# A change to a kernel

A Trainium2 kernel in Tile. Each change is traced through the code before it is run; then its result is given, and at the end why.

## The inputs

From the reference program:

~~~python
kernel_name = 'mk_adj_preln_d2_adj_512_c6f238'
~~~

The reference program's inputs, by name, type and shape:

~~~text
x: float32 [64, 256, 512]
adj: bool [64, 256, 256]
L0_gnn_map_w: float32 [512, 512]
L0_gnn_map_b: float32 [512]
L0_gnn_q_w: float32 [512, 512]
L0_gnn_q_b: float32 [512]
L0_gnn_k_w: float32 [512, 512]
L0_gnn_k_b: float32 [512]
L0_gnn_gcn_map_w: float32 [512, 512]
L0_gnn_gcn_map_b: float32 [512]
L0_gnn_gcn_W: float32 [64, 64]
L1_gnn_Wq: float32 [512, 256]
L1_gnn_Wk: float32 [512, 256]
L1_gnn_Wv: float32 [512, 256]
L1_gnn_Wo: float32 [256, 512]
L1_gnn_bo: float32 [512]
~~~

## The kernel

This version passes the check below. Parts that the changes do not touch are left out, as marked.

~~~python
from contextlib import ExitStack
import concourse.bass as bass
import concourse.tile as tile
from concourse import mybir
from concourse.masks import make_identity
from concourse._compat import with_exitstack
F32 = mybir.dt.float32
BF16 = mybir.dt.bfloat16
I32 = mybir.dt.int32
U8 = mybir.dt.uint8
U16 = mybir.dt.uint16
AF = mybir.ActivationFunctionType
ALU = mybir.AluOpType
AX = mybir.AxisListType
BIG = 2.0 ** 100
LN_EPS = 1e-5
COS_EPS = 1e-8
THRESHOLD = 0.1
SUM_MAX = 2.0 ** 60
class Weights:
    BLOCKS = ((0, 0), (1, 0), (1, 1), (0, 1))
    def __init__(self, nc, const, a):
        P, D, DH = 128, a["x"].shape[2], 64
        self.nc, self.const, self.a = nc, const, a
        self.ident = const.tile([P, P], F32, name="ident")
        make_identity(nc, self.ident)
        self.gb = const.tile([P, D // P], F32, name="gb")
        nc.gpsimd.dma_start(out=self.gb, in_=a["gcn_map_b"].rearrange("(c p) -> p c", p=P))
        self.below = const.tile([P, 1], F32, name="below")
        nc.vector.memset(self.below, -THRESHOLD)
        self.ones = const.tile([P, DH], F32, name="ones")
        nc.vector.memset(self.ones, 1.0)
        self.blk32 = const.tile([P, 32], F32, name="blk32")
# ... lines 34 to 36 left out
        self.two = const.tile([P, 2, 32], F32, name="two")
# ... lines 38 to 40 left out
        self.wc = const.tile([P, 7, D // P // 2, D // 2], F32, name="wc")
        self.bc = const.tile([P, D], F32, name="bc")
    def load_w(self, key, name):
        ap = self.a[key]
        t = self.const.tile([128, ap.shape[0] // 128, ap.shape[1]], F32, name=name)
        self.nc.sync.dma_start(out=t, in_=ap.rearrange("(c p) f -> p c f", p=128))
        return t
    def load_seven(self, keys, name, queues=1):
        aps = [self.a[k] for k in (keys if isinstance(keys, tuple) else (keys, keys))]
        half = aps[0].shape[0] // 2
        width = aps[0].shape[1] if isinstance(keys, tuple) else aps[0].shape[1] // 2
        t = self.const.tile([128, 7, half // 128, width], F32, name=name)
        for n, (i, j) in enumerate(self.BLOCKS):
            f = 0 if isinstance(keys, tuple) else j * width
            block = aps[j][i * half:(i + 1) * half, f:f + width]
            queue = (self.nc.sync, self.nc.scalar)[n % queues]
            queue.dma_start(out=t[:, n], in_=block.rearrange("(c p) f -> p c f", p=128))
        return t
    def finish_seven(self, t):
        sub = self.nc.vector.tensor_sub
        sub(t[:, 5], t[:, 2], t[:, 3])
        sub(t[:, 3], t[:, 3], t[:, 0])
        sub(t[:, 4], t[:, 2], t[:, 3])
        sub(t[:, 6], t[:, 1], t[:, 4])
    def load_b(self, key, name):
        ap = self.a[key]
        t = self.const.tile([128, ap.shape[0] // 128], F32, name=name)
        self.nc.gpsimd.dma_start(out=t, in_=ap.rearrange("(c p) -> p c", p=128))
        return t
    def load_map(self):
        self.wm, self.bm = self.load_seven("map_wT", "wm", 2), self.load_b("map_b", "bm")
    def load_scores(self):
        self.wq, self.bq = self.load_seven("q_wT", "wq"), self.load_b("q_b", "bq")
        self.wk, self.bk = self.load_seven("k_wT", "wk"), self.load_b("k_b", "bk")
    def load_rest(self):
        self.wv1 = self.load_seven("Wv", "wv1")
        self.wqk1 = self.load_seven(("Wq", "Wk"), "wqk1")
        self.wo1 = self.load_w("Wo", "wo1")
        bo = self.a["bo"]
        self.bo_b = self.const.tile([128, bo.shape[0]], F32, name="bo_b")
        self.nc.sync.dma_start(out=self.bo_b, in_=bass.AP(tensor=bo.tensor, offset=bo.offset,
                                                            ap=[[0, 128], [1, bo.shape[0]]]))
    def load_folded(self, gws):
        gw = self.a["gcn_map_w"].rearrange("(c p) f -> p c f", p=128)
        for k, t in enumerate(gws):
            self.nc.sync.dma_start(out=t, in_=gw[:, 2 * k:2 * k + 2, :])
    def load_twice(self, gt):
        self.nc.vector.memset(gt, 0.0)
        for j in range(2):
            self.nc.gpsimd.dma_start(out=gt[j * 64:(j + 1) * 64, j * 64:(j + 1) * 64], in_=self.a["gcn_WT"])
    def fold(self, gws, gt, bank, put, cs):
        nc, P = self.nc, 128
        NKC = self.gb.shape[1]
        for c in cs:
            p = bank(f"p_wc{c}", [P, NKC * P])
            for k in range(NKC):
                nc.tensor.matmul(p[:, k * P:(k + 1) * P], gws[k // 2][:, k % 2, c * P:(c + 1) * P], gt,
                                 start=True, stop=True)
            put(c, p)
    def spread_bias(self, gbb):
        self.nc.vector.tensor_copy(gbb, self.gb[:, :, None].to_broadcast([128, self.gb.shape[1], 128]))
    def fold_bias(self, gbb, gt, bank):
        nc, P = self.nc, 128
        NKC = self.gb.shape[1]
        p = bank("p_bc", [P, NKC * P])
        for k in range(NKC):
            nc.tensor.matmul(p[:, k * P:(k + 1) * P], gbb[:, k, :], gt, start=True, stop=True)
        nc.scalar.copy(self.bc, p)
    def put_seven(self, c, p):
        i, k = divmod(c, self.wc.shape[2])
        half = self.wc.shape[3]
        for j in range(2):
            self.nc.scalar.copy(self.wc[:, self.BLOCKS.index((i, j)), k, :], p[:, j * half:(j + 1) * half])
@with_exitstack
def fast_path(ctx, tc, a, w, chk, out):
    nc = tc.nc
    x, adj = a["x"], a["adj"]
    B, S, D = x.shape
    P, DH = 128, 64
    H0, NKC = D // DH, D // P
    INNER = a["Wq"].shape[1]
    H1, NIC = INNER // DH, INNER // P
    NT = S // P
    SCALE = DH ** -0.5
    io = ctx.enter_context(tc.tile_pool(name="io", bufs=4))
    sb2 = ctx.enter_context(tc.tile_pool(name="sb2", bufs=2))
    sb1 = ctx.enter_context(tc.tile_pool(name="sb1", bufs=1))
    small = ctx.enter_context(tc.tile_pool(name="small", bufs=4))
    dram = ctx.enter_context(tc.tile_pool(name="dram", bufs=2, space=bass.MemoryType.DRAM))
    ring = ctx.enter_context(tc.tile_pool(name="ring", bufs=8, space=bass.MemoryType.PSUM))
# ... lines 131 to 133 left out
    def bank(name, shape=(P, 2, S), dtype=F32):
        return ring.tile(list(shape), dtype, tag="bank", name=name)
    class Graph:
        pass
    def load(i):
        g = Graph()
        g.i, g.e, g.d, g.far = i, {}, {}, {}
        g.xs = io.tile([P, NT, D], F32, tag="xs", name=f"xs{i}")
        nc.sync.dma_start(out=g.xs, in_=x_t[i])
        g.ad = io.tile([P, NT, S], U8, tag="ad", name=f"ad{i}", bufs=3)
        nc.sync.dma_start(out=g.ad, in_=adj_t[i])
        return g
    def moments(g, tag):
        st = small.tile([P, NT, 6], F32, tag="st", name=f"st{tag}", bufs=2)
        g.mv = small.tile([P, NT, 2], F32, tag="mv", name=f"mv{tag}")
        for t in range(NT):
            nc.vector.bn_stats(st[:, t, :], g.xs[:, t, :])
            nc.vector.bn_aggr(g.mv[:, t, :], st[:, t, :])
        g.rs = small.tile([P, NT], F32, tag="rs", name=f"rs{tag}")
        nc.vector.tensor_scalar_add(g.rs, g.mv[:, :, 1], LN_EPS)
    def deviations(g):
        nc.scalar.activation(g.rs, g.rs, AF.Sqrt)
        nc.vector.reciprocal(g.rs, g.rs)
    def normalized(g, tag):
        g.xn = []
        for t in range(NT):
            xn = sb2.tile([P, D], F32, tag="xn", name=f"xn{tag}_{t}")
            nc.vector.tensor_scalar(xn, g.xs[:, t, :], g.mv[:, t, 0:1], g.rs[:, t:t + 1],
                                    op0=ALU.subtract, op1=ALU.mult)
            g.xn.append(xn)
    def turned(g, tag, home):
        hT = sb1.tile([P, NKC, S], F32, tag=home, name=f"hT{tag}")
        for t, xn in enumerate(g.xn):
            p = bank(f"p_t{tag}_{t}", [P, NKC, P])
            for c in range(NKC):
                nc.tensor.transpose(p[:, c, :], xn[:, c * P:(c + 1) * P], w.ident)
            nc.scalar.activation(hT[:, :, t * P:(t + 1) * P], p, AF.Relu)
        return hT
    def below_zero(g):
        g.less = small.tile([P, NT], F32, tag="less", name=f"less{g.i}", bufs=2)
        nc.vector.tensor_scalar_mul(g.less, g.mv[:, :, 0], -1.0)
    def shifts(g, tag):
        g.shift = small.tile([P, NT], F32, tag="shift", name=f"shift{tag}")
        for t in range(NT):
            nc.scalar.activation(g.shift[:, t:t + 1], g.less[:, t:t + 1], AF.Copy, scale=g.rs[:, t:t + 1])
        g.flat = sb1.tile([P, NT, 2, D], U16, tag="kT", name=f"flat{tag}")
        g.turn = sb1.tile([P, 2, NKC, S], U16, tag="nT", name=f"turn{tag}")
    def scaled(g, tag, t):
        g.xn = sb2.tile([P, D], F32, tag="xn", name=f"xn{tag}_{t}")
        nc.scalar.activation(g.xn, g.xs[:, t, :], AF.Relu, bias=g.shift[:, t:t + 1], scale=g.rs[:, t:t + 1])
    def sent(g, t):
        bits = g.xn.bitcast(U16).rearrange("p (d k) -> p k d", k=2)
        for k in range(2):
            nc.scalar.copy(g.flat[:, t, k, :], bits[:, k, :])
            nc.sync.dma_start_transpose(out=g.turn[:, k, :, t * P:(t + 1) * P], in_=g.flat[:, t, k, :])
    def joined(g, tag):
        g.hT = sb1.tile([P, NKC, S], F32, tag="hT", name=f"hT{tag}")
        g.bits = g.hT.bitcast(U16).rearrange("p c (q k) -> p k c q", k=2)
    def join(g, k):
        nc.scalar.copy(g.bits[:, k], g.turn[:, k])
    HC = NKC // 2
    def left_factors(src, tag, name, between=lambda: None):
        a = [src[:, HC * k:HC * (k + 1), t * P:(t + 1) * P] for t in range(2) for k in range(2)]
        ss = sb1.tile([P, 4, HC, P], F32, tag=tag, name=f"{tag}{name}")
        nc.gpsimd.tensor_add(ss[:, 0], a[2], a[3])
        nc.gpsimd.tensor_sub(ss[:, 1], ss[:, 0], a[0])
        between()
        nc.gpsimd.tensor_sub(ss[:, 2], a[0], a[2])
        nc.gpsimd.tensor_sub(ss[:, 3], a[1], ss[:, 1])
        return a + [ss[:, k] for k in range(4)]
    def seven_products(left, wt, bias, dst, name, tokens_first=False):
        a11, a12, a21, a22, s1, s2, s3, s4 = left
        opened = set()
        def product(p, region, block, src):
            for c in range(HC):
                if tokens_first:
                    nc.tensor.matmul(region, src[:, c, :], wt[:, block, c, :],
                                     start=p not in opened, stop=True, skip_group_check=True)
                    opened.add(p)
                    continue
                for f in range(HC):
                    nc.tensor.matmul(region[:, f, :], wt[:, block, c, f * P:(f + 1) * P], src[:, c, :],
                                     start=p not in opened, stop=True, skip_group_check=True)
                    opened.add(p)
        shape = [P, HC * P] if tokens_first else [P, HC, P]
        def biased(region, features, what):
            t = sb2.tile(shape, F32, tag=f"u{what}", name=f"u{what}{name}")
            if bias is None:
                nc.scalar.copy(t, region)
                return t
            if tokens_first:
                nc.vector.tensor_add(t, region, bias[:, features * HC * P:(features + 1) * HC * P])
                return t
            for f in range(HC):
                m = HC * features + f
                nc.scalar.activation(t[:, f, :], region[:, f, :], AF.Identity, bias=bias[:, m:m + 1])
            return t
        def out(tokens, features, x, y):
            if tokens_first:
                d = dst[:, tokens, HC * P * features:HC * P * (features + 1)]
            else:
                d = dst[:, HC * features:HC * (features + 1), tokens * P:(tokens + 1) * P]
            nc.vector.tensor_add(d, x, y)
        p24 = bank(f"{name}_24", [P, 2] + shape[1:])
        product("24", p24[:, 0], 1, a12)
        if tokens_first:
            yield
        product("24", p24[:, 1], 6, a22)
        p2 = biased(p24[:, 0], 0, 2)
        p4 = biased(p24[:, 1], 0, 4)
        yield
        pz = bank(f"{name}_z", shape)
        product("z", pz, 0, a11)
        out(0, 0, pz, p2)
        p53 = bank(f"{name}_53", [P, 2] + shape[1:])
        product("53", p53[:, 0], 3, s1)
        product("53", p53[:, 1], 2, s4)
        p5 = biased(p53[:, 0], 1, 5)
        yield
        product("z", pz, 4, s2)
        u4 = sb1.tile(shape, F32, tag="uu", name=f"uu{name}")
        nc.vector.tensor_add(u4, pz, p5)
        out(0, 1, p53[:, 1], u4)
        yield
        product("z", pz, 5, s3)
        out(1, 1, pz, p5)
        out(1, 0, pz, p4)
        yield
    def both_homes(i):
        return sb1.tile([P, NT, S], F32, tag="v", name=f"homes{i}")
    def edges(g, home=None):
        adb = (both_homes(g.i) if home is None else home)[:, 1, :].bitcast(BF16).rearrange("p (t q) -> p t q", q=S)
        nc.gpsimd.tensor_scalar(adb, g.ad, -1.0, 1.0, op0=ALU.mult, op1=ALU.add)
        g.keep = small.tile([P, NT], F32, tag="keep", name=f"keep{g.i}")
        nc.gpsimd.tensor_copy(g.keep, adb[:, :, 0])
        g.mask = sb2.tile([P, NT, S], BF16, tag="mask", name=f"mask{g.i}", bufs=3)
        for t in range(NT):
            nc.sync.dma_start_transpose(out=g.mask[:, :, t * P:(t + 1) * P], in_=adb[:, t, :])
    def mapped(g):
        g.mT = sb1.tile([P, NKC, S], F32, tag="mT", name=f"mT{g.i}")
        return seven_products(g.left_h, w.wm, w.bm, g.mT, f"p_m{g.i}")
    def squares(g):
        g.sq = sb1.tile([P, NKC, S], F32, tag="wide", name=f"sq{g.i}")
        for n in range(2):
            c = slice(2 * n, 2 * n + 2)
            nc.scalar.activation(g.sq[:, c, :], g.mT[:, c, :], AF.Square)
    def halved(g, between=lambda: None):
        g.left_m = left_factors(g.mT, "sm", g.i, between)
    def messages(g):
        g.sem = sb2.tile([P, NT, D], F32, tag="sem", name=f"sem{g.i}")
        return seven_products(g.left_h, w.wc, w.bc, g.sem, f"p_s{g.i}", tokens_first=True)
    def norms(g):
        p = bank(f"p_n{g.i}", [P, S])
        for c in range(NKC):
            nc.tensor.matmul(p[32 * c:32 * (c + 1), :], w.blk32, g.sq[:, c, :], start=True, stop=True)
        return p
    def lengths(g, p):
        g.rn = sb1.tile([P, S], F32, tag="rn", name=f"rn{g.i}")
        nc.vector.tensor_scalar_max(g.rn, p, COS_EPS * COS_EPS)
    def sent_by_head(rows, step, name):
        n = P // step
        by = dram.tile([n // 2, 2, S], F32, tag=f"by{step}", name=f"by_{name}")
        nc.sync.dma_start(out=by.rearrange("c s q -> (c s) q"), in_=rows[::step, :])
        return by
    def by_head(by, dst):
        for s in range(2):
            nc.sync.dma_start(out=dst[s * DH:(s + 1) * DH],
                              in_=by[None, :, s, :].to_broadcast([DH, by.shape[0], S]))
    def spread(g):
        g.nT = sb1.tile([P, NKC, S], F32, tag="nT", name=f"nT{g.i}")
        by_head(sent_by_head(g.rn, 16, f"rn{g.i}"), g.nT)
    def units(g):
        nc.vector.tensor_mul(g.nT, g.nT, g.mT)
    def queries(g):
        g.qT = sb1.tile([P, NKC, S], F32, tag="qT", name=f"qT{g.i}")
        return seven_products(g.left_m, w.wq, w.bq, g.qT, f"p_q{g.i}")
    def keys(g):
        g.kT = sb1.tile([P, NKC, S], F32, tag="kT", name=f"kT{g.i}")
        return seven_products(g.left_m, w.wk, w.bk, g.kT, f"p_k{g.i}")
    def products(rows, cols, c, name):
        ps = [bank(f"{name}_{s}", [P, NT, S]) for s in range(2)]
        for j in range(NT):
            for s in range(2):
                h = slice(s * DH, (s + 1) * DH)
                nc.tensor.matmul(ps[s][:, j, :], rows[h, c, j * P:(j + 1) * P], cols[h, c, :], start=True, stop=True)
        return ps
    def exps(ps, name):
        e = sb2.tile([P, 2, NT * S], F32, tag="e", name=f"e{name}", bufs=6)
        for s, p in enumerate(ps):
            nc.scalar.activation(e[:, s, :], p.rearrange("p j q -> p (j q)"), AF.Exp, scale=SCALE)
        return e
    def masked(e, mask, edges):
        m = mask.rearrange("p j q -> p (j q)")[:, None, :].to_broadcast([P, 2, NT * S])
        if edges:
            nc.vector.scalar_tensor_tensor(e, m, 0.5, e, op0=ALU.is_lt, op1=ALU.mult)
        else:
            nc.vector.tensor_mul(e, e, m)
    def halves(e, name):
        d = sb2.tile([P, 2, S], F32, tag="d", name=f"d{name}", bufs=6)
        nc.gpsimd.tensor_add(d, e[:, :, :S], e[:, :, S:])
        return d
    def weighed(av, n, vs, q, h0):
        for j in range(NT):
            for s in range(2):
                nc.tensor.matmul(av[s * DH:(s + 1) * DH, n, :], vs[:, j, (h0 + s) * DH:(h0 + s + 1) * DH],
                                 q[:, s, j * S:(j + 1) * S], start=(j == 0), stop=(j == NT - 1))
    def cosines(g, c):
        ps = [bank(f"co{g.i}_{c}_{s}", [P, NT, S]) for s in range(2)]
        for j in range(NT):
            for s in range(2):
                h = slice(s * DH, (s + 1) * DH)
                nc.tensor.matmul(ps[s][:, j, j * P:], g.nT[h, c, j * P:(j + 1) * P], g.nT[h, c, j * P:],
                                 start=(j == 0), stop=True, skip_group_check=True)
        return ps
    def far_off(g, c, co):
        up = sb2.tile([P, 2, P], BF16, tag="up", name=f"up{g.i}_{c}", bufs=4)
        for s, p in enumerate(co):
            nc.scalar.activation(up[:, s, :], p[:, 0, P:], AF.Relu, bias=w.below)
            for lo, hi in ((0, S), (S + P, 2 * S)):
                e = g.e[c][:, s, lo:hi]
                nc.vector.scalar_tensor_tensor(e, p.rearrange("p j q -> p (j q)")[:, lo:hi], THRESHOLD, e,
                                               op0=ALU.is_gt, op1=ALU.mult)
        g.far[c] = sb2.tile([P, 2, P], BF16, tag="far", name=f"far{g.i}_{c}", bufs=4)
        nc.sync.dma_start_transpose(out=g.far[c], in_=up.rearrange("p s q -> p (s q)"))
    def far_added(g, c, half):
        nc.gpsimd.tensor_add(g.d[c], g.d[c], g.e[c][:, :, half * S:(half + 1) * S])
    def far_back(g, c):
        e = g.e[c][:, :, S:S + P]
        nc.vector.scalar_tensor_tensor(e, g.far[c], 0.0, e, op0=ALU.is_gt, op1=ALU.mult)
    def values(g, n):
        av = bank(f"av{g.i}_{n}")
        for c in (2 * n, 2 * n + 1):
            weighed(av, c - 2 * n, g.sem, g.e[c], 2 * c)
        return av
    def unsigned(g, n, av):
        nc.scalar.activation(g.avs[:, 2 * n:2 * n + 2, :], av, AF.Relu)
    def heads_sent(g, n, av):
        bits = av.bitcast(U16).rearrange("p c (q k) -> p k c q", k=2)
        if n == 0:
            g.heads = sb1.tile([P, 2, NKC, NT, P], U16, tag="sh", name=f"heads{g.i}")
        for k in range(2):
            flat = g.avs[:, 2 * n + k, :].bitcast(U16)
            nc.scalar.copy(flat.rearrange("p (c q) -> p c q", q=S), bits[:, k])
            nc.sync.dma_start_transpose(out=g.heads[:, k, 2 * n:2 * n + 2].rearrange("p c t f -> p (c t) f"), in_=flat)
    def heads_joined(g, n):
        bits = g.sem.bitcast(U16).rearrange("p t (c f k) -> p k c t f", k=2, f=P)
        c = slice(2 * n, 2 * n + 2)
        for k in range(2):
            nc.scalar.copy(bits[:, k, c], g.heads[:, k, c])
    def sums(g, parts, name):
        sm = bank(f"{name}{g.i}", [P, S])
        summed(sm, parts, range(NKC))
        return sm
    def summed(sm, parts, cs):
        for c in cs:
            ps = parts(c)
            for j, part in enumerate(ps):
                for s in range(2):
                    n, k = divmod(2 * c + s, 4)
                    nc.tensor.matmul(sm[32 * k:32 * (k + 1), :], w.two[:, n, :], part[:, s, :],
                                     start=(n == 0 and j == 0), stop=(n == 1 and j == len(ps) - 1))
    def total(g, sm):
        g.homes = both_homes(g.i)
        g.sms = g.homes[:, 0, :]
        nc.scalar.activation(g.sms, sm, AF.Copy, accum_out=chk[:, g.i, 0:1])
    def both(e):
        return [e[:, :, m * S:(m + 1) * S] for m in range(NT)]
    def sums_back(g):
        rt = bank(f"rt{g.i}", [P, NT, P])
        for t in range(NT):
            nc.tensor.transpose(rt[:, t, :], g.sms[:, t * P:(t + 1) * P], w.ident)
        r = small.tile([P, NT, 2, 4], F32, tag="r", name=f"r{g.i}", bufs=1)
        nc.vector.reciprocal(r, rt.rearrange("p t (k n) -> p t n k", n=32)[:, :, :2, :])
        rc = small.tile([P, NT, 2, 4], F32, tag="rc", name=f"rc{g.i}", bufs=1)
        nc.scalar.activation(rc, r, AF.Copy, accum_out=chk[:, g.i, 1:2])
        g.rk = small.tile([P, NT, H0], F32, tag="rk", name=f"rk{g.i}", bufs=1)
        for t in range(NT):
            nc.vector.tensor_scalar_mul(g.rk[:, t, :], r[:, t].rearrange("p n k -> p (n k)"), g.keep[:, t:t + 1])
    def heads_added(g, t):
        o = sb2.tile([P, H0, DH], F32, tag="xn", name=f"o{g.i}_{t}")
        nc.vector.scalar_tensor_tensor(o, g.sem[:, t, :].rearrange("p (h d) -> p h d", d=DH), 0.0,
                                       g.rk[:, t, :, None].to_broadcast([P, H0, DH]), op0=ALU.max, op1=ALU.mult)
        nc.vector.tensor_add(g.xs[:, t, :], g.xs[:, t, :], o.rearrange("p h d -> p (h d)"))
    def heads_back(g):
        for t in range(NT):
            p = bank(f"p_l{g.i}_{t}", [P, NKC, P])
            for c in range(NKC):
                nc.tensor.transpose(p[:, c, :], g.avs[:, c, t * P:(t + 1) * P], w.ident)
            o = sb2.tile([P, H0, DH], F32, tag="xn", name=f"o{g.i}_{t}")
            nc.vector.tensor_mul(o, p.rearrange("p c (h d) -> p (c h) d", d=DH),
                                 g.rk[:, t, :, None].to_broadcast([P, H0, DH]))
            nc.gpsimd.tensor_add(g.xs[:, t, :], g.xs[:, t, :], o.rearrange("p h d -> p (h d)"))
    def queries_keys1(g):
        g.left = left_factors(g.h1T, "sh", f"1_{g.i}")
        qk = sb1.tile([P, 2 * NIC, S], F32, tag="qk1", name=f"qk1_{g.i}")
        g.q1T, g.k1T = qk[:, :NIC, :], qk[:, NIC:, :]
        return seven_products(g.left, w.wqk1, None, qk, f"p_qk1{g.i}")
    def values_in(g):
        a11, a12, a21, a22, s1, s2, s3, s4 = g.left
        HI = INNER // 2
        g.v = sb1.tile([P, NT, INNER], F32, tag="v", name=f"v{g.i}")
        opened = set()
        def product(p, region, block, src):
            for c in range(HC):
                nc.tensor.matmul(region, src[:, c, :], w.wv1[:, block, c, :], start=p not in opened, stop=True,
                                 skip_group_check=True)
                opened.add(p)
        def copied(region, what):
            t = sb2.tile([P, HI], F32, tag=f"u{what}", name=f"u{what}v{g.i}")
            nc.scalar.copy(t, region)
            return t
        def out(t, f, x, y):
            nc.vector.tensor_add(g.v[:, t, HI * f:HI * (f + 1)], x, y)
        p24 = bank(f"p_v{g.i}_24", [P, 2, HI])
        product("24", p24[:, 0], 1, a12)
        p2 = copied(p24[:, 0], 2)
        yield
        pz = bank(f"p_v{g.i}_z", [P, HI])
        product("z", pz, 0, a11)
        out(0, 0, pz, p2)
        p53 = bank(f"p_v{g.i}_53", [P, 2, HI])
        product("53", p53[:, 0], 3, s1)
        p5 = copied(p53[:, 0], 5)
        yield
        product("z", pz, 4, s2)
        u4 = sb1.tile([P, HI], F32, tag="uu", name=f"uuv{g.i}")
        nc.vector.tensor_add(u4, pz, p5)
        product("53", p53[:, 1], 2, s4)
        yield
        product("z", pz, 5, s3)
        product("24", p24[:, 1], 6, a22)
        p4 = copied(p24[:, 1], 4)
        out(0, 1, p53[:, 1], u4)
        out(1, 1, pz, p5)
        out(1, 0, pz, p4)
        yield
    def values1(b):
        av = bank(f"av1_{b.i}")
        for c in range(NIC):
            weighed(av, c, b.v, b.e1[c], 2 * c)
        return av
    def own(b, home):
        own = sb1.tile([P, 2, NIC, S], F32, tag=home, name=f"own{b.i}")
        b.avs1, b.z = own[:, 0], own[:, 1]
    def sums1(b, parts):
        zb = bank(f"zb{b.i}", [P, S])
        for c in range(NIC):
            ps = parts(c)
            for j, part in enumerate(ps):
                for s in range(2):
                    h = 2 * c + s
                    nc.tensor.matmul(zb[32 * h:32 * (h + 1), :], w.ones[:, :32], part[:, s, :],
                                     start=(j == 0), stop=(j == len(ps) - 1))
        b.zb = zb
    def summed_up(b):
        nc.scalar.activation(b.zb, b.zb, AF.Copy, accum_out=chk[:, b.i, 2:3])
    def inverted(b):
        b.rz = sb1.tile([P, S], F32, tag="rz", name=f"rz{b.i}")
        nc.vector.reciprocal(b.rz, b.zb)
        b.by = sent_by_head(b.rz, 32, f"rz{b.i}")
    def spread_inverses(b):
        by_head(b.by, b.z)
    def divided(b):
        nc.vector.tensor_mul(b.avs1, b.avs1, b.z)
    def result(b, t):
        p = bank(f"p_o{b.i}_{t}", [P, D])
        for c in range(NIC):
            nc.tensor.matmul(p, b.avs1[:, c, t * P:(t + 1) * P], w.wo1[:, c, :], start=(c == 0), stop=(c == NIC - 1))
        nc.vector.tensor_add(b.xs[:, t, :], p, b.xs[:, t, :])
    def period(i):
        g, nx = graphs[i], graphs[i + 1]
        b, n2 = graphs.get(i - 1), graphs.get(i + 2)
        def off_edges(*cs):
            for c in cs:
                masked(g.e[c], g.mask, edges=False)
        def halved_sums(*cs):
            for c in cs:
                g.d[c] = halves(g.e[c], f"0_{i}_{c}")
        if b:
            b.e1 = [exps(products(b.k1T, b.q1T, c, f"sc1_{b.i}_{c}"), f"1_{b.i}_{c}") for c in range(NIC)]
        for c in range(NKC):
            g.e[c] = exps(products(g.kT, g.qT, c, f"sc0_{i}_{c}"), f"0_{i}_{c}")
        if b:
            for c in range(NIC):
                masked(b.e1[c], b.mask, edges=True)
        m, s = mapped(nx), messages(nx)
        next(m)
        next(s)
        if n2:
            nc.scalar.activation(n2.rs, n2.rs, AF.Sqrt)
        off_edges(0, 1)
        halved_sums(1, 0)
        if b:
            b.d1 = [halves(b.e1[c], f"1_{b.i}_{c}") for c in range(NIC)]
        units(g)
        next(m)
        off_edges(2)
        if n2:
            nc.vector.reciprocal(n2.rs, n2.rs)
        halved_sums(2)
        next(m)
        next(s)
        next(m)
        for c in range(NKC):
            far_off(g, c, cosines(g, c))
            if c == 0:
                off_edges(3)
                halved(nx, lambda: halved_sums(3))
        for c in range(NKC):
            far_added(g, c, 0)
        squares(nx)
        if n2:
            shifts(n2, f"0_{n2.i}")
            scaled(n2, f"0_{n2.i}", 0)
        q = queries(nx)
        next(q)
        if n2:
            sent(n2, 0)
            scaled(n2, f"0_{n2.i}", 1)
        if b:
            sums1(b, lambda c: [b.d1[c]])
            own(b, "qk1")
            inverted(b)
        p_n = norms(nx)
        next(s)
        if n2:
            sent(n2, 1)
        if b:
            spread_inverses(b)
            summed_up(b)
        next(q)
        lengths(nx, p_n)
        for c in range(2):
            far_back(g, c)
            far_added(g, c, 1)
        next(s)
        next(q)
        for c in range(2, NKC):
            far_back(g, c)
            far_added(g, c, 1)
        next(s)
        g.avs = sb1.tile([P, NKC, S], F32, tag="wide", name=f"avs{i}")
        for n in range(2):
            heads_sent(g, n, values(g, n))
        if b:
            nc.scalar.copy(b.avs1, values1(b))
        heads_joined(g, 0)
        total(g, sums(g, lambda c: [g.d[c]], "sm"))
        next(q)
        if b:
            divided(b)
        heads_joined(g, 1)
        k = keys(nx)
        next(k)
        sums_back(g)
        heads_added(g, 0)
        if b:
            nc.scalar.activation(b.rz, b.rz, AF.Copy, accum_out=chk[:, b.i, 3:4])
        if n2:
            joined(n2, f"0_{n2.i}")
            join(n2, 0)
        next(k)
        heads_added(g, 1)
        if n2:
            edges(n2, g.homes)
        moments(g, f"1_{i}")
        deviations(g)
        normalized(g, f"1_{i}")
        next(k)
# ... lines 603 to 605 left out
        nc.scalar.activation(nx.rn, nx.rn, AF.Sqrt)
        nc.scalar.activation(spare[:, 1:], spare[:, :1], AF.Exp)
        if b:
            for t in range(NT):
                result(b, t)
            nc.sync.dma_start(out=out_t[b.i], in_=b.xs)
        if i + 3 < B:
            graphs[i + 3] = load(i + 3)
        g.h1T = turned(g, f"1_{i}", "wide")
        if n2:
            join(n2, 1)
        j = queries_keys1(g)
        for t in range(NT):
            nc.gpsimd.tensor_add(g.xs[:, t, :], g.xs[:, t, :], w.bo_b)
        next(k)
        next(j)
        v = values_in(g)
        next(v)
        nc.vector.reciprocal(nx.rn, nx.rn)
        spread(nx)
        for step in (j, v, j, v, j, v):
            next(step)
        if n2:
            n2.left_h = left_factors(n2.hT, "sh", n2.i)
        if i + 3 < B:
            moments(graphs[i + 3], f"0_{i + 3}")
            below_zero(graphs[i + 3])
    def closing():
        g, b = graphs[B - 1], graphs.get(B - 2)
        for c in range(NKC):
            g.e[c] = exps(products(g.kT, g.qT, c, f"sc0_{g.i}_{c}"), f"0_{g.i}_{c}")
        units(g)
        co = [cosines(g, c) for c in range(3)]
        for c in range(NKC):
            masked(g.e[c], g.mask, edges=False)
        se = sums(g, lambda c: both(g.e[c]), "se")
        for c in range(3):
            far_off(g, c, co[c])
        first = sb1.tile([P, S], F32, tag="rn", name="first")
        nc.scalar.activation(first, se, AF.Copy, accum_out=chk[:, g.i, 0:1])
# ... lines 646 to 650 left out
        if b:
            for c in range(NIC):
                masked(b.e1[c], b.mask, edges=True)
        g.avs = sb1.tile([P, NKC, S], F32, tag="wide", name=f"avs{g.i}")
        for n in range(2):
            unsigned(g, n, values(g, n))
        nc.scalar.activation(spare[:, 1:], spare[:, :1], AF.Sqrt)
# ... lines 658 to 660 left out
        g.sms = sb2.tile([P, S], F32, tag="d", name=f"sms{g.i}", bufs=6)
# ... lines 662 to 671 left out
        if b:
            nc.scalar.copy(b.avs1, av)
        normalized(g, f"1_{g.i}")
        kept_busy(9, "warm1")
        nc.scalar.activation(spare[:, 1:], spare[:, :1], AF.Exp)
        if b:
            inverted(b)
            spread_inverses(b)
        g.h1T = turned(g, f"1_{g.i}", "wide")
        j = queries_keys1(g)
# ... lines 682 to 684 left out
        for step in (j, v, j, v, j, v, j, v):
            next(step)
        g.e1 = [exps(products(g.k1T, g.q1T, c, f"sc1_{g.i}_{c}"), f"1_{g.i}_{c}") for c in range(NIC)]
# ... lines 688 to 706 left out
        spent = sb2.tile([P, NIC, S], F32, tag="xn", name="spent")
        nc.scalar.activation(spent, z, AF.Copy, accum_out=chk[:, g.i, 2:3])
        nc.scalar.activation(spent, g.z, AF.Copy, accum_out=chk[:, g.i, 3:4])
# ... lines 710 to 715 left out
    def normal_input(g):
        g.hT = turned(g, f"0_{g.i}", "hT")
        g.left_h = left_factors(g.hT, "sh", g.i)
    def kept_busy(n, name):
        p = bank(name, [P, P])
        for _ in range(n):
            nc.tensor.matmul(p, w.ident, w.ident, start=True, stop=True)
    with tc.manual_schedule():
        spare = small.tile([P, 2], F32, tag="spare", name="spare", bufs=1)
        nc.vector.memset(spare, 0.0)
        graphs = {0: load(0)}
        w.load_map()
        gws = [sb2.tile([P, 2, D], F32, tag="e", name=f"gw{k}", bufs=6) for k in range(2)]
        w.load_folded(gws)
        gt = sb2.tile([P, P], F32, tag="e", name="gt", bufs=6)
# ... lines 731 to 734 left out
        def normal(n):
            moments(graphs[n], f"0_{n}")
            deviations(graphs[n])
            normalized(graphs[n], f"0_{n}")
# ... lines 739 to 744 left out
        gbb = sb2.tile([P, NKC, P], F32, tag="xn", name="gbb")
# ... lines 746 to 771 left out
        for step in (k, q, k, q, k, s, s, s, s):
            next(step)
        if B > 1:
            graphs[1].hT = turned(graphs[1], "0_1", "hT")
        next(s)
        if B > 1:
            graphs[1].left_h = left_factors(graphs[1].hT, "sh", 1)
        if B > 2:
            moments(graphs[2], "0_2")
            below_zero(graphs[2])
# ... lines 782 to 785 left out
def general_path(ctx, tc, a, w, out):
    nc = tc.nc
    x, adj = a["x"], a["adj"]
    B, S, D = x.shape
    P, DH = 128, 64
    H0, NKC = D // DH, D // P
    INNER = a["Wq"].shape[1]
    H1, NIC = INNER // DH, INNER // P
    NT = S // P
    SCALE = DH ** -0.5
    one = ctx.enter_context(tc.tile_pool(name="gone", bufs=1))
    wq = one.tile([P, NKC, D], F32, tag="gwq", name="gwq")
    nc.sync.dma_start(out=wq, in_=a["q_wT"].rearrange("(c p) f -> p c f", p=P))
    wm = one.tile([P, NKC, D], F32, tag="gwm", name="gwm")
    nc.sync.dma_start(out=wm, in_=a["map_wT"].rearrange("(c p) f -> p c f", p=P))
    wc = one.tile([P, NKC, D], F32, tag="gwc", name="gwc")
    two = ctx.enter_context(tc.tile_pool(name="gtwo", bufs=2))
    gws = [two.tile([P, 2, D], F32, tag="ge", name=f"ggw{k}") for k in range(2)]
    w.load_folded(gws)
    gt = one.tile([P, P], F32, tag="ggt", name="ggt")
    w.load_twice(gt)
    ident_b = one.tile([P, P], BF16, tag="gident", name="gident")
    nc.vector.tensor_copy(ident_b, w.ident)
    wv1 = one.tile([P, NKC, INNER], F32, tag="gWv", name="gWv")
    nc.sync.dma_start(out=wv1, in_=a["Wv"].rearrange("(c p) f -> p c f", p=P))
    wk = one.tile([P, NKC, D], F32, tag="gwk", name="gwk")
    nc.sync.dma_start(out=wk, in_=a["k_wT"].rearrange("(c p) f -> p c f", p=P))
    wq1, wk1 = (one.tile([P, NKC, INNER], F32, tag=f"g{k}", name=f"g{k}") for k in ("Wq", "Wk"))
    for t, k in ((wq1, "Wq"), (wk1, "Wk")):
        nc.sync.dma_start(out=t, in_=a[k].rearrange("(c p) f -> p c f", p=P))
    small = ctx.enter_context(tc.tile_pool(name="gsmall", bufs=4))
    ps2 = ctx.enter_context(tc.tile_pool(name="gps2", bufs=2, space=bass.MemoryType.PSUM))
    ps1 = ctx.enter_context(tc.tile_pool(name="gps1", bufs=4, space=bass.MemoryType.PSUM))
    blk = one.tile([P, P], F32, tag="gblk", name="gblk")
# ... lines 820 to 825 left out
    def bank(name, shape):
        return ps1.tile(shape, F32, tag="gbank", name=name)
    def norm_relu_T(xs, tag):
        hT = one.tile([P, NKC, S], F32, tag="ghT", name=f"ghT{tag}")
        for t in range(NT):
            st = small.tile([P, 6], F32, tag="gst", name=f"gst{tag}_{t}")
            mv = small.tile([P, 2], F32, tag="gmv", name=f"gmv{tag}_{t}")
            rs = small.tile([P, 1], F32, tag="grs", name=f"grs{tag}_{t}")
# ... lines 834 to 838 left out
            xn = two.tile([P, D], F32, tag="gxn", name=f"gxn{tag}_{t}")
# ... lines 840 to 845 left out
    def features_first(wt, src, m, name):
        p = bank(name, [P, S])
        nk = wt.shape[1]
        for c in range(nk):
            nc.tensor.matmul(p, wt[:, c, m * P:(m + 1) * P], src[:, c, :], start=(c == 0), stop=(c == nk - 1))
        return p
    def tokens_first(wt, src, t, name):
        nk, width = wt.shape[1], wt.shape[2]
        p = bank(name, [P, width])
        for c in range(nk):
            nc.tensor.matmul(p, src[:, c, t * P:(t + 1) * P], wt[:, c, :], start=(c == 0), stop=(c == nk - 1))
        return p
    def exp_scores(neg, qT, kT, t, c0, name, sums=None):
        sc = ps2.tile([P, 2, 2, S], F32, tag="gsc", name=f"gsc{name}")
# ... lines 860 to 866 left out
        mx = small.tile([P, 2, 2], F32, tag="gmx", name=f"gmx{name}")
        nc.vector.tensor_reduce(mx, sc, AX.X, ALU.max)
        nc.vector.tensor_scalar_mul(mx, mx, -SCALE)
        e = two.tile([P, 2, 2, S], F32, tag="ge", name=f"ge{name}")
# ... lines 871 to 876 left out
    def mix(e, v, h0, name):
        eT = two.tile([P, 2, 2, NT, P], F32, tag="geT", name=f"geT{name}")
# ... lines 879 to 893 left out
    with tc.For_i(0, B) as b:
        xs = one.tile([P, NT, D], F32, tag="gxs", name="gxs")
        nc.sync.dma_start(out=xs, in_=x_t[:, bass.ds(b * NT, NT), :])
        ad = one.tile([P, NT, S], U8, tag="gad", name="gad")
        nc.sync.dma_start(out=ad, in_=adj_t[:, bass.ds(b * NT, NT), :])
        neg0 = one.tile([P, NT, S], BF16, tag="gneg0", name="gneg0")
        nc.gpsimd.tensor_scalar(neg0, ad, -BIG, 0.0, op0=ALU.mult, op1=ALU.add)
        neg1 = one.tile([P, NT, S], BF16, tag="gneg1", name="gneg1")
        nc.gpsimd.tensor_scalar(neg1, ad, -1.0, BIG, op0=ALU.add, op1=ALU.mult)
        keep = one.tile([P, NT], F32, tag="gkeep", name="gkeep")
        nc.gpsimd.tensor_scalar(keep, ad[:, :, 0], -1.0, 1.0, op0=ALU.mult, op1=ALU.add)
        hT = norm_relu_T(xs, "0")
        mT = one.tile([P, NKC, S], F32, tag="gmT", name="gmT")
        nT = one.tile([P, NKC, S], F32, tag="gnT", name="gnT")
# ... lines 908 to 910 left out
        sem = one.tile([P, NT, H0, DH + 1], F32, tag="gsem", name="gsem")
# ... lines 912 to 916 left out
        for m in range(NKC):
            sq = two.tile([P, S], F32, tag="gsq", name=f"gsq{m}")
# ... lines 919 to 921 left out
            rn = two.tile([P, S], F32, tag="grn", name=f"grn{m}")
# ... lines 923 to 926 left out
        qT = one.tile([P, NKC, S], F32, tag="gqT", name="gqT")
        kT = one.tile([P, NKC, S], F32, tag="gkT", name="gkT")
# ... lines 929 to 933 left out
        for t in range(NT):
            for g in range(H0 // 4):
                name = f"0_{t}_{g}"
                zs = small.tile([P, 4], F32, tag="gzs", name=f"gzs{name}")
                e = exp_scores(neg0, qT, kT, t, 2 * g, name, sums=zs)
                co = ps2.tile([P, 2, 2, S], F32, tag="gsc", name=f"gco{name}")
# ... lines 940 to 946 left out
                r = small.tile([P, 4], F32, tag="gr", name=f"gr{name}")
# ... lines 948 to 950 left out
                o = two.tile([P, 4, DH], F32, tag="go", name=f"go{name}")
# ... lines 952 to 955 left out
        hT = norm_relu_T(xs, "1")
        for t in range(NT):
            nc.gpsimd.tensor_add(xs[:, t, :], xs[:, t, :], w.bo_b)
        q1T = one.tile([P, NIC, S], F32, tag="gq1T", name="gq1T")
        k1T = one.tile([P, NIC, S], F32, tag="gk1T", name="gk1T")
# ... lines 961 to 963 left out
        v = one.tile([P, NT, H1, DH + 1], F32, tag="gv", name="gv")
# ... lines 965 to 968 left out
        for t in range(NT):
# ... lines 970 to 972 left out
            r = small.tile([P, 4], F32, tag="gr", name=f"gr{name}")
            nc.vector.reciprocal(r, av[:, :, DH])
            o = two.tile([P, 4, DH], F32, tag="go", name=f"go{name}")
# ... lines 976 to 980 left out
            oT = two.tile([P, NIC, P], F32, tag="goT", name=f"goT{name}")
# ... lines 982 to 985 left out
            y = two.tile([P, D], F32, tag="gy", name=f"gy{name}")
# ... lines 987 to 1009 left out
):
# ... lines 1011 to 1013 left out
    P = 128
    const = ctx.enter_context(tc.tile_pool(name="const", bufs=1))
    w = Weights(nc, const, a)
    B = x.shape[0]
    chk = const.tile([P, B, 4], F32, name="chk")
    nc.vector.memset(chk, 0.0)
    fast_path(tc, a, w, chk, out)
    bad = const.tile([1, 1], I32, name="bad")
    with tc.tile_pool(name="fps", bufs=1, space=bass.MemoryType.PSUM) as psum:
        nc.vector.tensor_single_scalar(chk, chk, SUM_MAX, op=ALU.is_le)
        ok = const.tile([P, 1], F32, name="ok")
        nc.vector.tensor_reduce(ok, chk, AX.XY, ALU.min)
        p = psum.tile([1, P], F32, name="p_ok")
        nc.tensor.transpose(p, ok, w.ident)
        low = const.tile([1, 1], F32, name="low")
# ... lines 1029 to 1032 left out
_INS = ["x", "adj", "L0_gnn_map_w", "L0_gnn_map_b", "L0_gnn_q_w", "L0_gnn_q_b", "L0_gnn_k_w", "L0_gnn_k_b",
        "L0_gnn_gcn_map_w", "L0_gnn_gcn_map_b", "L0_gnn_gcn_W", "L1_gnn_Wq", "L1_gnn_Wk", "L1_gnn_Wv",
        "L1_gnn_Wo", "L1_gnn_bo"]
_TRANSPOSED = {"L0_gnn_map_w", "L0_gnn_q_w", "L0_gnn_k_w", "L0_gnn_gcn_W"}
def kernel(**inputs):
# ... lines 1038 to 1044 left out
    for name in _INS:
# ... lines 1046 to 1048 left out
        args.append(nc.dram_tensor(f"in_{name}_dram", a.shape, _mybir.dt.from_np(a.dtype), kind="ExternalInput").ap())
    o = nc.dram_tensor("out_0_dram", inputs["x"].shape, _mybir.dt.float32, kind="ExternalOutput").ap()
# ... lines 1051 to 1055 left out
~~~

## The check

Each version is built for the chip and then run in the instruction-level simulator with its race detector on. The run must end, and the outputs must be finite and agree with the reference within bounds. A version can fail by a data race, a semaphore race, a deadlock, NaN or inf, wrong values, a read of memory that it has not written, or a refusal by the build. The simulator fills memory that was never written with NaN and refuses most reads of bytes that still belong to an earlier tile. Tile gives a tile its slot at its first write; tiles of one tag take their slots in the order in which the code first writes them, while other ready work may be reordered; a deadlock over slots is found when the kernel is built.

## Change 1, to the kernel above

~~~diff
--- before.py
+++ after.py
@@ -38,6 +38,8 @@
         nc.vector.memset(self.two, 0.0)
         for n in range(2):
             nc.vector.memset(self.two[:, n, n:n + 1], 1.0)
+        self.root = const.tile([P, 2], F32, name="root")
+        nc.vector.memset(self.root, -0.5)
         self.wc = const.tile([P, 7, D // P // 2, D // 2], F32, name="wc")
         self.bc = const.tile([P, D], F32, name="bc")
     def load_w(self, key, name):
@@ -143,17 +145,18 @@
         g.ad = io.tile([P, NT, S], U8, tag="ad", name=f"ad{i}", bufs=3)
         nc.sync.dma_start(out=g.ad, in_=adj_t[i])
         return g
-    def moments(g, tag):
-        st = small.tile([P, NT, 6], F32, tag="st", name=f"st{tag}", bufs=2)
-        g.mv = small.tile([P, NT, 2], F32, tag="mv", name=f"mv{tag}")
-        for t in range(NT):
-            nc.vector.bn_stats(st[:, t, :], g.xs[:, t, :])
-            nc.vector.bn_aggr(g.mv[:, t, :], st[:, t, :])
-        g.rs = small.tile([P, NT], F32, tag="rs", name=f"rs{tag}")
-        nc.vector.tensor_scalar_add(g.rs, g.mv[:, :, 1], LN_EPS)
+    def moments(g, tag, ts=range(NT)):
+        if 0 in ts:
+            g.st = small.tile([P, NT, 6], F32, tag="st", name=f"st{tag}", bufs=2)
+            g.mv = small.tile([P, NT, 2], F32, tag="mv", name=f"mv{tag}")
+        for t in ts:
+            nc.vector.bn_stats(g.st[:, t, :], g.xs[:, t, :])
+            nc.vector.bn_aggr(g.mv[:, t, :], g.st[:, t, :])
+        if NT - 1 in ts:
+            g.rs = small.tile([P, NT], F32, tag="rs", name=f"rs{tag}")
+            nc.vector.tensor_scalar_add(g.rs, g.mv[:, :, 1], LN_EPS)
     def deviations(g):
-        nc.scalar.activation(g.rs, g.rs, AF.Sqrt)
-        nc.vector.reciprocal(g.rs, g.rs)
+        nc.gpsimd.tensor_tensor(g.rs, g.rs, w.root, op=ALU.pow)
     def normalized(g, tag):
         g.xn = []
         for t in range(NT):
@@ -247,17 +250,17 @@
         out(0, 0, pz, p2)
         p53 = bank(f"{name}_53", [P, 2] + shape[1:])
         product("53", p53[:, 0], 3, s1)
-        product("53", p53[:, 1], 2, s4)
         p5 = biased(p53[:, 0], 1, 5)
         yield
         product("z", pz, 4, s2)
         u4 = sb1.tile(shape, F32, tag="uu", name=f"uu{name}")
         nc.vector.tensor_add(u4, pz, p5)
-        out(0, 1, p53[:, 1], u4)
+        product("53", p53[:, 1], 2, s4)
         yield
         product("z", pz, 5, s3)
+        out(0, 1, p53[:, 1], u4)
+        out(1, 0, pz, p4)
         out(1, 1, pz, p5)
-        out(1, 0, pz, p4)
         yield
     def both_homes(i):
         return sb1.tile([P, NT, S], F32, tag="v", name=f"homes{i}")
@@ -322,6 +325,17 @@
         for s, p in enumerate(ps):
             nc.scalar.activation(e[:, s, :], p.rearrange("p j q -> p (j q)"), AF.Exp, scale=SCALE)
         return e
+    def scores(g):
+        for cs in ((0, 1), (2, 3)):
+            ps = {c: [bank(f"sc0_{g.i}_{c}_{s}", [P, NT, S]) for s in range(2)] for c in cs}
+            for j in range(NT):
+                for c in cs:
+                    for s in range(2):
+                        h = slice(s * DH, (s + 1) * DH)
+                        nc.tensor.matmul(ps[c][s][:, j, :], g.kT[h, c, j * P:(j + 1) * P], g.qT[h, c, :],
+                                         start=(j == 0), stop=True, skip_group_check=True)
+            for c in cs:
+                g.e[c] = exps(ps[c], f"0_{g.i}_{c}")
     def masked(e, mask, edges):
         m = mask.rearrange("p j q -> p (j q)")[:, None, :].to_broadcast([P, 2, NT * S])
         if edges:
@@ -500,47 +514,36 @@
         for c in range(NIC):
             nc.tensor.matmul(p, b.avs1[:, c, t * P:(t + 1) * P], w.wo1[:, c, :], start=(c == 0), stop=(c == NIC - 1))
         nc.vector.tensor_add(b.xs[:, t, :], p, b.xs[:, t, :])
+    def attended(g, *cs):
+        for c in cs:
+            masked(g.e[c], g.mask, edges=False)
+            g.d[c] = halves(g.e[c], f"0_{g.i}_{c}")
     def period(i):
         g, nx = graphs[i], graphs[i + 1]
         b, n2 = graphs.get(i - 1), graphs.get(i + 2)
-        def off_edges(*cs):
-            for c in cs:
-                masked(g.e[c], g.mask, edges=False)
-        def halved_sums(*cs):
-            for c in cs:
-                g.d[c] = halves(g.e[c], f"0_{i}_{c}")
         if b:
             b.e1 = [exps(products(b.k1T, b.q1T, c, f"sc1_{b.i}_{c}"), f"1_{b.i}_{c}") for c in range(NIC)]
         for c in range(NKC):
-            g.e[c] = exps(products(g.kT, g.qT, c, f"sc0_{i}_{c}"), f"0_{i}_{c}")
-        if b:
-            for c in range(NIC):
-                masked(b.e1[c], b.mask, edges=True)
+            far_off(g, c, cosines(g, c))
+        for c in range(NKC):
+            far_added(g, c, 0)
         m, s = mapped(nx), messages(nx)
         next(m)
         next(s)
-        if n2:
-            nc.scalar.activation(n2.rs, n2.rs, AF.Sqrt)
-        off_edges(0, 1)
-        halved_sums(1, 0)
-        if b:
-            b.d1 = [halves(b.e1[c], f"1_{b.i}_{c}") for c in range(NIC)]
-        units(g)
         next(m)
-        off_edges(2)
-        if n2:
-            nc.vector.reciprocal(n2.rs, n2.rs)
-        halved_sums(2)
+        if b:
+            b.d1 = []
+            for c in range(NIC):
+                masked(b.e1[c], b.mask, edges=True)
+                b.d1.append(halves(b.e1[c], f"1_{b.i}_{c}"))
         next(m)
         next(s)
         next(m)
-        for c in range(NKC):
-            far_off(g, c, cosines(g, c))
-            if c == 0:
-                off_edges(3)
-                halved(nx, lambda: halved_sums(3))
-        for c in range(NKC):
-            far_added(g, c, 0)
+        if n2:
+            moments(n2, f"0_{n2.i}")
+            below_zero(n2)
+            deviations(n2)
+        halved(nx)
         squares(nx)
         if n2:
             shifts(n2, f"0_{n2.i}")
@@ -550,19 +553,10 @@
         if n2:
             sent(n2, 0)
             scaled(n2, f"0_{n2.i}", 1)
-        if b:
-            sums1(b, lambda c: [b.d1[c]])
-            own(b, "qk1")
-            inverted(b)
-        p_n = norms(nx)
         next(s)
         if n2:
             sent(n2, 1)
-        if b:
-            spread_inverses(b)
-            summed_up(b)
         next(q)
-        lengths(nx, p_n)
         for c in range(2):
             far_back(g, c)
             far_added(g, c, 1)
@@ -572,72 +566,86 @@
             far_back(g, c)
             far_added(g, c, 1)
         next(s)
-        g.avs = sb1.tile([P, NKC, S], F32, tag="wide", name=f"avs{i}")
+        g.avs = sb1.tile([P, NKC, S], F32, tag="hT", name=f"avs{i}")
         for n in range(2):
             heads_sent(g, n, values(g, n))
         if b:
+            own(b, "qk1")
             nc.scalar.copy(b.avs1, values1(b))
+        if b:
+            sums1(b, lambda c: [b.d1[c]])
+            inverted(b)
         heads_joined(g, 0)
         total(g, sums(g, lambda c: [g.d[c]], "sm"))
+        lengths(nx, norms(nx))
+        if b:
+            summed_up(b)
         next(q)
-        if b:
-            divided(b)
         heads_joined(g, 1)
         k = keys(nx)
         next(k)
         sums_back(g)
-        heads_added(g, 0)
-        if b:
-            nc.scalar.activation(b.rz, b.rz, AF.Copy, accum_out=chk[:, b.i, 3:4])
+        next(k)
         if n2:
             joined(n2, f"0_{n2.i}")
             join(n2, 0)
+        heads_added(g, 0)
+        if b:
+            nc.scalar.activation(b.rz, b.rz, AF.Copy, accum_out=chk[:, b.i, 3:4])
         next(k)
         heads_added(g, 1)
         if n2:
             edges(n2, g.homes)
+        if b:
+            spread_inverses(b)
+        nc.scalar.activation(nx.rn, nx.rn, AF.Sqrt)
+        nc.scalar.activation(spare[:, 1:], spare[:, :1], AF.Exp)
+        next(k)
         moments(g, f"1_{i}")
         deviations(g)
-        normalized(g, f"1_{i}")
-        next(k)
         if i == 0:
             w.finish_seven(w.wqk1)
             w.finish_seven(w.wv1)
-        nc.scalar.activation(nx.rn, nx.rn, AF.Sqrt)
-        nc.scalar.activation(spare[:, 1:], spare[:, :1], AF.Exp)
-        if b:
-            for t in range(NT):
-                result(b, t)
+        scores(nx)
+        if b:
+            divided(b)
+            result(b, 0)
+        normalized(g, f"1_{i}")
+        nc.vector.reciprocal(nx.rn, nx.rn)
+        if n2:
+            join(n2, 1)
+        spread(nx)
+        last = i + 2 == B
+        attend = (lambda *cs: [masked(nx.e[c], nx.mask, edges=False) for c in cs]) if last else (
+            lambda *cs: attended(nx, *cs))
+        attend(0)
+        g.h1T = turned(g, f"1_{i}", "wide")
+        if b:
+            result(b, 1)
             nc.sync.dma_start(out=out_t[b.i], in_=b.xs)
         if i + 3 < B:
             graphs[i + 3] = load(i + 3)
-        g.h1T = turned(g, f"1_{i}", "wide")
-        if n2:
-            join(n2, 1)
         j = queries_keys1(g)
-        for t in range(NT):
-            nc.gpsimd.tensor_add(g.xs[:, t, :], g.xs[:, t, :], w.bo_b)
-        next(k)
+        attend(1)
         next(j)
         v = values_in(g)
         next(v)
-        nc.vector.reciprocal(nx.rn, nx.rn)
-        spread(nx)
-        for step in (j, v, j, v, j, v):
-            next(step)
+        next(j)
+        attend(2)
+        next(j)
+        next(v)
+        attend(3)
+        next(j)
+        next(v)
+        next(v)
         if n2:
             n2.left_h = left_factors(n2.hT, "sh", n2.i)
-        if i + 3 < B:
-            moments(graphs[i + 3], f"0_{i + 3}")
-            below_zero(graphs[i + 3])
+        for t in range(NT):
+            nc.gpsimd.tensor_add(g.xs[:, t, :], g.xs[:, t, :], w.bo_b)
+        units(nx)
     def closing():
         g, b = graphs[B - 1], graphs.get(B - 2)
-        for c in range(NKC):
-            g.e[c] = exps(products(g.kT, g.qT, c, f"sc0_{g.i}_{c}"), f"0_{g.i}_{c}")
-        units(g)
         co = [cosines(g, c) for c in range(3)]
-        for c in range(NKC):
-            masked(g.e[c], g.mask, edges=False)
         se = sums(g, lambda c: both(g.e[c]), "se")
         for c in range(3):
             far_off(g, c, co[c])
@@ -654,7 +662,6 @@
         g.avs = sb1.tile([P, NKC, S], F32, tag="wide", name=f"avs{g.i}")
         for n in range(2):
             unsigned(g, n, values(g, n))
-        nc.scalar.activation(spare[:, 1:], spare[:, :1], AF.Sqrt)
         if not b:
             w.finish_seven(w.wqk1)
             w.finish_seven(w.wv1)
@@ -673,7 +680,6 @@
             nc.scalar.copy(b.avs1, av)
         normalized(g, f"1_{g.i}")
         kept_busy(9, "warm1")
-        nc.scalar.activation(spare[:, 1:], spare[:, :1], AF.Exp)
         if b:
             inverted(b)
             spread_inverses(b)
@@ -774,11 +780,11 @@
         if B > 1:
             graphs[1].hT = turned(graphs[1], "0_1", "hT")
         next(s)
+        scores(g)
+        attended(g, *range(NKC))
+        units(g)
         if B > 1:
             graphs[1].left_h = left_factors(graphs[1].hT, "sh", 1)
-        if B > 2:
-            moments(graphs[2], "0_2")
-            below_zero(graphs[2])
         for i in range(B - 1):
             period(i)
         closing()
~~~

### Trace

1. The diff, hunk by hunk.
 - `__init__`: new const tile `root` [128, 2] F32, memset to -0.5.
 - `moments`: `ts` argument, `g.st` kept on the graph; tags `st`, `mv`, `rs`.
 - `deviations`: Sqrt plus reciprocal become one GpSimd `tensor_tensor` with `ALU.pow`.
 - `seven_products`: `product("53", p53[:, 1], 2, s4)` moves one stage later; `out(0, 1, p53[:, 1], u4)` moves from stage 3 to stage 4; the last two outputs swap. Bank `_53`, tag `uu`.
 - `scores`: new; four banks per pair of `c`, tag `e`.
 - `attended`: new; tags `e`, `d`.
 - `period`: scores, masks and `units` move to the end of the preceding period; cosines move to the front; `moments(n2)` moves in; `g.avs` goes from tag `wide` to `hT`; `own`, `sums1`, `norms` move later; the j/v interleave changes.
 - `closing`: scores, units, masks and two table warm-ups are removed.
 - Prologue: `scores(g)`, `attended(g, ...)`, `units(g)` are added and `moments(graphs[2])` removed.

2. `root`: `nc.vector.memset(self.root, -0.5)` covers both columns. `g.rs` is [P, NT]. `both_homes` as [P, NT, S] is split as `[:, 0]` and `[:, 1]`, and `left_factors` uses two token blocks, so NT = 2 and the shapes agree. All operands are in SBUF, which GpSimd can reach. `rs` already contains variance plus 1e-5, positive, so the power -0.5 is finite. The Trainium skill does not say whether GpSimd has a pow; nothing printed refuses it.

3. `moments(n2)` now precedes `below_zero(n2)`, `deviations(n2)` and `shifts(n2)` in the same period. Thus `mv`, `rs` and `less` are all written before `shifts` and `scaled` read them, and n2.xs was loaded earlier. Closed by that order.

4. The `_53` bank. Is the second half still an overwrite? The first product issues `start=p not in opened` as True once, which clears the bits of the whole 2 KiB bank; shape [P, 2, 256] F32 is exactly 2048 bytes. The later product writes columns whose bits are still clear, so its c = 0 matmul overwrites and c = 1 accumulates. The Trainium skill's PSUM page states this clearing by bank and quadrant. The intervening ScalarE or VectorE read does not touch the bits. Values: `out(0, 1)` still adds p53[:, 1] to u4, and u4 was formed from pz before s3 was added. Arithmetic is intact.

5. `uu` slot lifetime. `u4 = sb1.tile(shape, F32, tag="uu", ...)` comes from `sb1`, `bufs=1`: a single slot shared by every generator. Before, u4 was written and read inside one stage. Now it is written in stage 3 and read after the `yield`, in stage 4. Can another generator write its own `uu` between the two?
 Stages: a features-first generator has four yields: (1) p24, p2, p4; (2) pz, p53, p5; (3) u4; (4) outputs. `tokens_first` adds a yield, so `messages` has five: u4 at s4, outputs at s5.

6. Interleaves in `period`, by hand.
 - m and s at the front: m1, s1, m2, m3, s2, m4. u4 of m is written at m3 and read at m4; s2 only makes p2 and p4. No clash.
 - j and v at the end: j1, v1, j2, j3, v2, j4, v3, v4. `uu` of j lives j3 to j4, then `uuv` lives v3 to v4. No clash.
 - k alone: k1 to k4 in sequence, after q4. No clash.
 - q and s in the middle: `next(q)` is q1; `next(s)` is s3; `next(q)` is q2; `far_back` for c = 0, 1; then the unchanged `next(s)`, `next(q)` give s4, q3; `far_back` for c = 2, 3; `next(s)` is s5; q4 follows `total`.
 So the order is s4, q3, s5, and the clash sits here.

7. Following s4, q3, s5 through the slot. At s4, `nc.vector.tensor_add(u4, pz, p5)` gives `uup_s` the only `uu` slot. At q3, the same line with `uup_q` is the first write of the next `uu` tile, so it must wait for the release of `uup_s`. That release depends on its last reader, `out(0, 1, p53[:, 1], u4)`, which is `nc.vector.tensor_add(d, x, y)` and is issued only at s5. Both are VectorE instructions. The blocks run inside `with tc.manual_schedule():`, which points to the written order being kept, and VectorE is a strict FIFO per the Trainium skill. The q3 add stands ahead of the s5 add in that queue and waits for it: a cycle.

8. Could something break the cycle? The shape does not matter, since both take the same tag: `[P, HC*P]` and `[P, HC, P]` are the same bytes in one slot. No `bufs=` override is on the `uu` tile. Only hoisting the s5 add above the q3 add would free it, and a kept order does not do that. Every line between s4 and s5 is either printed or unchanged diff context. The cycle is met in period 0 whenever B is at least 2, as nx always exists there; the `i + 3` prefetch and `n2` branches suggest a larger B.

9. The remaining tags, briefly. `hT` for `g.avs`: the last readers of nx.hT through `left_h` are m4 and s5, both before `heads_sent`; n2's `joined` comes after the transposes that read `avs`. `nT`: g.nT is last read by the cosines, `turn` is first written in `sent(n2, 0)`, and `join(n2, 1)` reads it before `spread(nx)` writes `nT`. `kT`: `flat` is used after the previous scores and before keys. `e` with 6 slots: four `e0` plus two `e1`; `d` likewise four plus two. `qk1`: `result(b, 1)` precedes `queries_keys1`. These close.

10. `scores` banks: for each bank j = 0 carries start over columns 0 to 255 and clears the bank, and j = 1 then overwrites 256 to 511. Four banks per pair fit a ring of eight. The two heads use different banks, so row tiles do not share one.

11. Prologue: `scores(g)` needs q and k of graph 0 finished; its generator steps are partly in left-out lines, so whether `uu` also collides there is not settled. `closing` is partly left out as well; neither is needed.

12. Weighing. Values, PSUM flags and moved reads close. The one fault is the `uu` slot in the s4, q3, s5 order: a VectorE write waits on a later VectorE read, in period 0, under a hand-kept order. The build's search for slot deadlocks would meet it before any simulation. The forecast is a deadlock; the doubt lies in whether the order can be relaxed.

Verdict before the run: it deadlocks (chance of passing: 6 in 100).

### Result

The version deadlocked.

~~~text
DeadlockException: Deadlock detected!
Tile uup_k0_429 (needed by I-430, InstTensorTensor from kernel.py::257) is waiting for a slot of tag 'uu' of pool 'sb1' (bufs=1); all of that tag's slots are held by uup_q0_419.
If the tiles on a line above must be live at the same time, raise bufs= for their tag or give some of them another tag.
  line 1057, in kernel: with _tile.TileContext(nc) as tc:
~~~

## Trying a fix

Steps 5 and 7 found the slot fault. The message shows it in the prologue that step 11 left open: `(k, q, k, q, k, ...)` likely runs q3, k3, q4, so `uup_k0_429` waits for `uup_q0_419`. Closing's j3, v3, j4 clashes too; reusing dead `p2` cures all.

~~~diff
--- before.py
+++ after.py
@@ -254,10 +254,9 @@
         yield
         product("z", pz, 4, s2)
-        u4 = sb1.tile(shape, F32, tag="uu", name=f"uu{name}")
-        nc.vector.tensor_add(u4, pz, p5)
+        nc.vector.tensor_add(p2, pz, p5)
         product("53", p53[:, 1], 2, s4)
         yield
         product("z", pz, 5, s3)
-        out(0, 1, p53[:, 1], u4)
+        out(0, 1, p53[:, 1], p2)
         out(1, 0, pz, p4)
         out(1, 1, pz, p5)
~~~

`p2` is last read by `out(0, 0, pz, p2)`, so stage 3 may overwrite it, and no memory is added. Its tile now lives to stage 4, just as `p4` does under a tag with the same two slots; at most two generators overlap in the printed orders. `uu` remains with `values_in` alone. The doubt is a fault the deadlock hid: the GpSimd pow, the longer hold on the `_53` bank, or left-out prologue and closing lines. Chance of passing: 77 in 100.

The patched version passed the check.

The run confirms that reusing `p2` removes the deadlock and that no fault hidden behind it fails the check; the patched version was not run on a chip. The patch cures the fault and keeps the later product and output. It gives up the early release of the `u2` slot, now held to stage 4. The order marked likely needs no guess: four stages and the printed tuple before `scores(g)` fix it. Moving `out(0, 1, p53[:, 1], u4)` back to stage 3 would also end the overlap, but undo that line.

## Why change 1 failed

The deciding rule is that a tag with one slot cannot hold two live tiles when the second first write stands before the first tile's last read in a kept order. `bufs=1` of `sb1` and `tc.manual_schedule()` are in the code. Before the change, the write and the read of `u4` in `seven_products` stood in one stage, with no `yield` at which another generator could run.

On a chip. The build stops while the instructions are being ordered, so no program exists and nothing reaches a chip.

The trace in hindsight. Step 5 found the true mechanism, and step 7 followed it, but at a later pair than the reported one. Step 8, "The cycle is met in period 0", is false as the place of the stop: the message names tiles of graph 0's keys and queries, stepped before `period(0)`. Step 12 repeats "in period 0", and its "The one fault is the `uu` slot in the s4, q3, s5 order" is false, since the prologue pair is a fault too. Step 9 is false in "the last readers of nx.hT through `left_h` are m4 and s5": those stages read `s3`, which lies in the `sh` tile, and the last reads of `nx.hT` there are `product("z", pz, 0, a11)` at m2 and s3; its conclusion about the `hT` slot stands. Step 11, "so whether `uu` also collides there is not settled", is false: the printed tuple with three k and two q, followed by `scores(g)`, settles it. The s4, q3, s5 count in step 6 holds, but that pair was not run to. The result settles step 12's doubt that the order might be relaxed, for the prologue pair. The patched version also takes away the period pair, since `seven_products` no longer has a `uu` tile.

To carry over. When a change moves a tile's last read past a `yield` in a generator, check every printed interleave, the prologue's step tuple included, for first writes of the same tag in between that need more slots than the tag has; with `bufs=1` one such write is enough.
